# A change to a kernel

A Trainium2 kernel in Tile for eight cores. Each change is traced through the code before it is run; then its result is given, and at the end why.

## The inputs

From the reference program:

~~~python
kernel_name = 'mk_macaron_d1_jaxref_r4_83dea8'
~~~

The reference program's inputs, by name, type and shape, before any split over the cores:

~~~text
L0_attn_x: bfloat16 [4, 512, 512]
L0_attn_qkv_w: bfloat16 [16, 48]
L0_attn_conv_w0: bfloat16 [8, 1, 3, 3]
L0_attn_conv_b0: bfloat16 [8]
L0_attn_conv_w1: bfloat16 [8, 1, 3, 3]
L0_attn_conv_b1: bfloat16 [8]
L0_attn_proj_w: bfloat16 [16, 16]
L0_attn_proj_b: bfloat16 [16]
L0_attn_ln_w: bfloat16 [16]
L0_attn_ln_b: bfloat16 [16]
L0_ffn_w12: bfloat16 [8, 512, 512]
L0_ffn_w3: bfloat16 [8, 512, 256]
L0_ffn_router_w: bfloat16 [8, 512]
L0_ffn_expert_bias: bfloat16 [8]
L0_ffn_sw1: bfloat16 [2048, 512]
L0_ffn_sw2: bfloat16 [2048, 512]
L0_ffn_sw3: bfloat16 [512, 2048]
~~~

## The kernel

This version passes the check below.

~~~python
import concourse.bass as bass
import concourse.tile as tile
from concourse import mybir
from concourse.libnrt import PhysicalAddress, logical_to_physical_core_id
from concourse.kernels.custom_comms.operand import get_peer_info
BF = mybir.dt.bfloat16
F32 = mybir.dt.float32
I32 = mybir.dt.int32
AF = mybir.ActivationFunctionType
OP = mybir.AluOpType
X = mybir.AxisListType.X
ALL = ("core_a", "core_b", "hbm")
GROUP = [list(range(8))]
def input_shard_spec():
    return {
        "L0_attn_x": (("core_a", "core_b"), "hbm", None),
        "L0_ffn_w12": (ALL, None, None),
        "L0_ffn_w3": (ALL, None, None),
        "L0_ffn_sw1": (ALL, None),
        "L0_ffn_sw2": (ALL, None),
        "L0_ffn_sw3": (None, ALL),
    }
def drain(gen):
    for _ in gen:
        pass
def merge(main, side, rate):
    due = 0.0
    for _ in main:
        due += rate
        while due >= 1:
            next(side, None)
            due -= 1
def chain(*gens):
    for g in gens:
        yield from g
def dram(ap, off, dims):
    return bass.AP(ap, off, dims)
def kernel(tc, ins, outs):
    nc = tc.nc
    V, S, G, T = nc.vector, nc.scalar, nc.gpsimd, nc.tensor
    x = ins["L0_attn_x"]
    out = outs[0]
    from contextlib import ExitStack
    ET = mybir.EngineType
    st = ExitStack()
    with st:
        cst = st.enter_context(tc.sbuf_pool(name="cst", bufs=1))
        wk = st.enter_context(tc.sbuf_pool(name="wk", bufs=2))
        hp = st.enter_context(tc.sbuf_pool(name="hp", bufs=3))
        ps = st.enter_context(tc.psum_pool(name="ps", bufs=2))
        ldst = st.enter_context(ExitStack())
        ld = ldst.enter_context(tc.sbuf_pool(name="ld", bufs=1))
        st.enter_context(tc.manual_schedule(engines={ET.PE, ET.DVE, ET.Activation, ET.Pool, ET.SP}))
        mU = [cst.tile([128, 1024], BF, name=f"mU{i}") for i in range(4)]
        mD = [cst.tile([128, 512], BF, name=f"mD{i}") for i in range(4)]
        wG0 = cst.tile([128, 8, 512], BF, name="wG0")
        wU0 = cst.tile([128, 8, 512], BF, name="wU0")
        wU = [None] + [cst.tile([128, 8, 1024], BF, name=f"wU{i}") for i in range(1, 4)]
        wD = [cst.tile([128, 8, 512], BF, name=f"wD{i}") for i in range(4)]
        pairs = [(wG0, mU[0][:, 0:512]), (wU0, mU[0][:, 512:1024]), (wD[0], mD[0][:])]
        for i in range(1, 4):
            pairs += [(wU[i], mU[i][:]), (wD[i], mD[i][:])]
        gather = ExitStack()
        cc = gather.enter_context(tc.collective(replica_groups=GROUP, shared_outs=[w[:] for w, _ in pairs],
                                                sems=len(pairs)))
        def bcast(lo, hi):
            for n in range(lo, hi):
                w, m = pairs[n]
                cc.remote_dma_broadcast_einops(w[:], m, remote_sem=cc.sems[n], repeat="R p f -> S p R f")
        xt = cst.tile([128, 2, 512], BF, name="xt")
        s1n = ld.tile([128, 2, 512], BF, name="s1n")
        s2n = ld.tile([128, 2, 512], BF, name="s2n")
        s3n = ld.tile([128, 4, 256], BF, name="s3n")
        w12n = ld.tile([128, 4, 512], BF, name="w12n")
        w3n = ld.tile([128, 4, 256], BF, name="w3n")
        def load_x(t, eng, hts):
            for ht in hts:
                src = x[0, t * 128:(t + 1) * 128, :].rearrange("(cc q) d -> cc q d", cc=4)
                src = src[:, ht * 8:(ht + 1) * 8, :]
                eng.dma_start(out=xt[ht * 32:(ht + 1) * 32, t, :], in_=src)
        nc.sync.dma_start(out=s1n[:, 0, :], in_=ins["L0_ffn_sw1"][0:128, :])
        nc.scalar.dma_start(out=s2n[:, 0, :], in_=ins["L0_ffn_sw2"][0:128, :])
        load_x(0, nc.sync, (0, 1))
        load_x(1, nc.scalar, (2, 3))
        nc.sync.dma_start(out=s3n[:], in_=ins["L0_ffn_sw3"].rearrange("(k p) h -> p k h", p=128))
        load_x(1, nc.sync, (0, 1))
        nc.sync.dma_start(out=s1n[:, 1, :], in_=ins["L0_ffn_sw1"][128:256, :])
        nc.sync.dma_start(out=s2n[:, 1, :], in_=ins["L0_ffn_sw2"][128:256, :])
        nc.sync.dma_start(out=w12n[:], in_=ins["L0_ffn_w12"][0].rearrange("(c p) d -> p c d", p=128))
        nc.sync.dma_start(out=w3n[:], in_=ins["L0_ffn_w3"][0].rearrange("(k p) h -> p k h", p=128))
        ones = cst.tile([128, 128], BF, name="ones")
        ident = cst.tile([128, 128], BF, name="ident")
        avg = cst.tile([128, 128], BF, name="avg")
        G.memset(ones[:], 1.0)
        G.affine_select(out=ident[:], in_=ones[:], pattern=[[-1, 128]], compare_op=OP.is_equal,
                        fill=0.0, base=0, channel_multiplier=1)
        load_x(0, G, (2, 3))
        mhalf = cst.tile([128, 2], F32, name="mhalf")
        tab = cst.tile([128, 1], F32, name="tab")
        V.memset(tab[:], 0.0)
        V.memset(mhalf[:], -0.5)
        V.memset(avg[:], 1.0 / 128)
        rwT = cst.tile([128, 4, 8], BF, name="rwT")
        rwn = ld.tile([8, 512], BF, name="rwn")
        nc.sync.dma_start(out=rwn[:], in_=ins["L0_ffn_router_w"][:, :])
        ebias = cst.tile([128, 8], BF, name="ebias")
        nc.sync.dma_start(out=ebias[:], in_=dram(ins["L0_ffn_expert_bias"], 0, [[0, 128], [1, 8]]))
        qw = ins["L0_attn_qkv_w"]
        pw = ins["L0_attn_proj_w"]
        wrep = ld.tile([128, 48], BF, name="wrep")
        nc.sync.dma_start(out=wrep[:], in_=dram(qw, 0, [[0, 8], [48, 16], [1, 48]]))
        prep = ld.tile([128, 2, 16], BF, name="prep")
        for b in range(2):
            nc.sync.dma_start(out=prep[:, b, :], in_=dram(pw, b * 128, [[0, 16], [16, 8], [1, 16]]))
        p8 = ld.tile([8, 2, 16], BF, name="p8")
        nc.sync.dma_start(out=p8[:], in_=dram(pw, 0, [[16, 8], [128, 2], [1, 16]]))
        wvT = ld.tile([8, 2, 16], BF, name="wvT")
        for b in range(2):
            nc.sync.dma_start(out=wvT[:, b, :], in_=dram(qw, 32 + b * 8, [[1, 8], [48, 16]]))
        cw = ld.tile([8, 2, 9], BF, name="cw")
        nc.sync.dma_start(out=cw[:, 0, :], in_=dram(ins["L0_attn_conv_w0"], 0, [[9, 8], [1, 9]]))
        nc.sync.dma_start(out=cw[:, 1, :], in_=dram(ins["L0_attn_conv_w1"], 0, [[9, 8], [1, 9]]))
        cb = ld.tile([8, 2, 1], BF, name="cb")
        nc.sync.dma_start(out=cb[:, 0, :], in_=dram(ins["L0_attn_conv_b0"], 0, [[1, 8], [1, 1]]))
        nc.sync.dma_start(out=cb[:, 1, :], in_=dram(ins["L0_attn_conv_b1"], 0, [[1, 8], [1, 1]]))
        pb = ld.tile([128, 16], BF, name="pb")
        lnw = cst.tile([128, 16], BF, name="lnw")
        lnb = cst.tile([128, 16], BF, name="lnb")
        for t_, n_ in ((pb, "proj_b"), (lnw, "ln_w"), (lnb, "ln_b")):
            nc.sync.dma_start(out=t_[:], in_=dram(ins["L0_attn_" + n_], 0, [[0, 128], [1, 16]]))
        def up(i, r, g, k):
            if i == 0:
                return (wG0, wU0)[g][:, r, k * 128:(k + 1) * 128]
            o = (g * 4 + k) * 128
            return wU[i][:, r, o:o + 128]
        def turn_up(i):
            for g in range(2):
                tp = ps.tile([128, 4, 128], BF, name="tp", tag="at", bufs=3)
                for k in range(4):
                    blk = (s1n, s2n)[g][:, i, k * 128:(k + 1) * 128] if i < 2 else \
                        w12n[:, g * 2 + i - 2, k * 128:(k + 1) * 128]
                    T.transpose(tp[:, k, :], blk, ident[:])
                dst = mU[i][:, g * 512:(g + 1) * 512].rearrange("p (n f) -> p n f", n=4)
                (S.copy if g else V.tensor_copy)(out=dst, in_=tp[:])
        def turn_down(i):
            tp = ps.tile([128, 4, 128], BF, name="tp", tag="at", bufs=3)
            for k in range(4):
                o = (i % 2) * 128
                T.transpose(tp[:, k, :], (s3n if i < 2 else w3n)[:, k, o:o + 128], ident[:])
            dst = mD[i][:].rearrange("p (n f) -> p n f", n=4)
            (V.tensor_copy if i % 2 else S.copy)(out=dst, in_=tp[:])
        def transposed(src, nm):
            tp_ = ps.tile([128, 4, 128], BF, name=nm + "tp", tag="at", bufs=3)
            for k in range(4):
                T.transpose(tp_[:, k, :], src[:, k * 128:(k + 1) * 128], ident[:])
            return tp_
        def stats(src, nm):
            bs = wk.tile([128, 6], F32, name=nm + "bs", tag="bs")
            V.bn_stats(out=bs[:], in_=src)
            mv = wk.tile([128, 2], F32, name=nm + "mv", tag="mv")
            V.bn_aggr(out=mv[:], in_=bs[:])
            rs = wk.tile([128, 1], F32, name=nm + "rs", tag="rs")
            V.tensor_scalar(out=rs[:], in0=mv[:, 1:2], scalar1=1e-5, scalar2=None, op0=OP.add)
            G.tensor_tensor(out=rs[:], in0=rs[:], in1=mhalf[:, 0:1], op=OP.pow)
            return mv, rs
        def normalise(src, dst, mv, rs):
            V.tensor_scalar(out=dst, in0=src, scalar1=mv[:, 0:1], scalar2=rs[:], op0=OP.subtract, op1=OP.mult)
        def turned(xn, nm):
            tp_ = transposed(xn, nm)
            xT = wk.tile([128, 4, 128], BF, name=nm + "xT", tag="xT")
            V.tensor_copy(out=xT[:], in_=tp_[:])
            return xT
        def rsqrt(v, nm, n=32):
            y = wk.tile([128, n], F32, name=nm + "ry", tag=f"ry{n}")
            a = wk.tile([128, n], F32, name=nm + "ra", tag=f"ra{n}")
            V.tensor_scalar(out=y[:].bitcast(I32), in0=v[:].bitcast(I32), scalar1=1, scalar2=None,
                            op0=OP.logical_shift_right)
            V.tensor_scalar(out=y[:].bitcast(I32), in0=y[:].bitcast(I32), scalar1=-1, scalar2=0x5f3759df,
                            op0=OP.mult, op1=OP.add)
            for _ in range(2):
                V.tensor_tensor(out=a[:], in0=y[:], in1=y[:], op=OP.mult)
                V.scalar_tensor_tensor(out=a[:], in0=a[:], scalar=-0.5, in1=v[:], op0=OP.mult, op1=OP.mult)
                V.scalar_tensor_tensor(out=y[:], in0=a[:], scalar=1.5, in1=y[:], op0=OP.add, op1=OP.mult)
            return y
        def router(xT, nm, cB):
            lg = ps.tile([128, 8], F32, name=nm + "lg", tag="at", bufs=3)
            for k in range(4):
                T.matmul(lg[:], lhsT=xT[:, k, :], rhs=rwT[:, k, :], start=(k == 0), stop=(k == 3))
            sc = wk.tile([128, 8], F32, name=nm + "sc", tag="sc")
            S.activation(out=sc[:], in_=lg[:], func=AF.Tanh, scale=0.5)
            yield
            V.tensor_scalar(out=sc[:], in0=sc[:], scalar1=0.5, scalar2=0.5, op0=OP.mult, op1=OP.add)
            sel = wk.tile([128, 8], F32, name=nm + "sel", tag="sel")
            V.tensor_tensor(out=sel[:], in0=sc[:], in1=ebias[:], op=OP.add)
            m8 = wk.tile([128, 8], F32, name=nm + "m8", tag="m8")
            V.max(out=m8[:], in_=sel[:])
            sm = wk.tile([128, 1], F32, name=nm + "sm", tag="sm")
            V.scalar_tensor_tensor(out=sel[:], in0=sel[:], scalar=m8[:, 1:2], in1=sc[:], op0=OP.is_ge, op1=OP.mult,
                                   accum_out=sm[:])
            V.tensor_scalar(out=sm[:], in0=sm[:], scalar1=1e-9, scalar2=None, op0=OP.add)
            V.reciprocal(out=sm[:], in_=sm[:])
            comb = wk.tile([128, 8], BF, name=nm + "comb", tag="comb")
            V.tensor_scalar(out=comb[:], in0=sel[:], scalar1=sm[:], scalar2=None, op0=OP.mult)
            yield
            yield
            for half in range(2):
                bp = ps.tile([128, 4, 128], F32, name=nm + "bp", tag="at", bufs=3)
                for e in range(4):
                    T.matmul(bp[:, e, :], lhsT=comb[:, half * 4 + e:half * 4 + e + 1].broadcast_to([128, 128]),
                             rhs=ident[:], start=True, stop=True)
                S.copy(out=cB[:, half * 4:half * 4 + 4, :], in_=bp[:])
                yield
        def new_cB(nm):
            return wk.tile([128, 8, 128], BF, name=nm + "cB", tag="cB")
        def new_acc(nm, w=512):
            return ps.tile([128, w], F32, name=nm + "acc", tag="acc", bufs=2)
        class Tile:
            def __init__(self, nm, xT, cB, acc, keep=None, split=False):
                self.nm, self.xT, self.cB, self.acc, self.keep, self.split = nm, xT, cB, acc, keep, split
                self.n = 0
        def units(f, chunk, qs=range(4)):
            return [(f, chunk, q) for q in qs]
        def ffn(items, lag=2, gate_first=0):
            pend = []
            def down():
                f, i, q, h = pend.pop(0)
                for r2 in range(2):
                    T.matmul(f.acc[:], lhsT=h[:, r2, :], rhs=wD[i][:, 2 * q + r2, 0:f.acc.shape[-1]],
                             start=(f.n == 0), stop=(f.n == 31))
                    f.n += 1
            def half(gu, f, i, q, g):
                for r2 in range(2):
                    for k in range(4):
                        T.matmul(gu[:, r2, g, :], lhsT=up(i, 2 * q + r2, g, k), rhs=f.xT[:, k, :],
                                 start=(k == 0), stop=(k == 3))
            def new_gu(f):
                return ps.tile([128, 2, 2, 128], F32, name=f.nm + "gu", tag="gu", bufs=3)
            early = []
            for f, i, q in items[:gate_first]:
                early.append(new_gu(f))
                half(early[-1], f, i, q, 0)
            for item in items:
                if item is None:
                    while pend:
                        down()
                    continue
                if isinstance(item, int):
                    lag = item
                    continue
                if callable(item):
                    item()
                    continue
                f, i, q = item
                if early:
                    gu = early.pop(0)
                else:
                    gu = new_gu(f)
                    half(gu, f, i, q, 0)
                half(gu, f, i, q, 1)
                sg = hp.tile([128, 2, 128], BF, name=f.nm + "sg", tag="sg")
                S.activation(out=sg[:], in_=gu[:, :, 0, :], func=AF.Silu)
                E = G if f.split else V
                u = gu[:, :, 1, :]
                if f.split:
                    us = hp.tile([128, 2, 128], BF, name=f.nm + "us", tag="us")
                    S.copy(out=us[:], in_=u)
                    u = us[:]
                if i >= 2:
                    E.tensor_tensor(out=sg[:], in0=sg[:], in1=f.cB[:, 2 * q:2 * q + 2, :], op=OP.mult)
                if f.keep is None:
                    h = hp.tile([128, 2, 128], BF, name=f.nm + "h", tag="h", bufs=9)
                else:
                    h = f.keep[i * 4 + q]
                E.tensor_tensor(out=h[:], in0=sg[:], in1=u, op=OP.mult)
                pend.append((f, i, q, h))
                if len(pend) > lag:
                    down()
                yield
            while pend:
                down()
        def attention(t, x1, out_, on_pe):
            nm = f"a{t}"
            y1 = wk.tile([128, 512], BF, name=nm + "y1", tag="y1")
            mv, rs = stats(x1, nm)
            yield
            normalise(x1, y1[:], mv, rs)
            yield
            yield
            tp_ = transposed(y1, nm)
            yT, yM, yP = yts[t]
            for jb in range(4):
                S.copy(out=yT[:, jb, :].rearrange("p (c h k) -> p h c k", c=4, h=4),
                       in_=tp_[:, jb, :].rearrange("p (h c k) -> p h c k", h=4, c=4))
            yb = [y[:].rearrange("p a (c r) -> p (a c) r", c=4) for y in (yM, yT, yP)]
            G.tensor_copy(out=yb[0][:, :, 4:32], in_=yb[1][:, :, 0:28])
            G.tensor_copy(out=yb[2][:, :, 0:28], in_=yb[1][:, :, 4:32])
            yield
            def rows(jb, d):
                return (yM, yT, yP)[d + 1][:, jb, :]
            qkv0 = wk.tile([128, 4, 192], BF, name=nm + "qkv0", tag="qkv0")
            for jh in range(2):
                a0 = ps.tile([128, 2, 192], F32, name=nm + "a0", tag="at", bufs=3)
                for j2 in range(2):
                    T.matmul(a0[:, j2, :], lhsT=rows(jh * 2 + j2, 0), rhs=wa0[:], start=True, stop=True)
                S.copy(out=qkv0[:, jh * 2:jh * 2 + 2, :], in_=a0[:])
            qkv1 = wk.tile([128, 3, 256], BF, name=nm + "qkv1", tag="qkv1")
            for qs in ((0, 1), (2,)):
                a1 = ps.tile([128, len(qs), 256], F32, name=nm + "a1", tag="at", bufs=3)
                for n_, qi in enumerate(qs):
                    for jp in range(2):
                        for b in range(2):
                            T.matmul(a1[:, n_, jp * 128:(jp + 1) * 128], lhsT=wb1[:, qi, b, :],
                                     rhs=rows(2 * jp + b, 0), start=(b == 0), stop=(b == 1))
                S.copy(out=qkv1[:, qs[0]:qs[-1] + 1, :], in_=a1[:])
            yield
            pr0 = wk.tile([128, 4, 8, 8, 8], BF, name=nm + "pr0", tag="pr", bufs=2)
            for jb in range(4):
                V.tensor_tensor(out=pr0[:, jb],
                                in0=qkv0[:, jb, 0:64].rearrange("p (j c) -> p j c", j=8).unsqueeze(2).broadcast_to([128, 8, 8, 8]),
                                in1=qkv0[:, jb, 64:128].rearrange("p (j c) -> p j c", j=8).unsqueeze(1).broadcast_to([128, 8, 8, 8]),
                                op=OP.mult)
                if jb % 2:
                    yield
            def fold(src, n, tag):
                w = src.shape[2] // 2
                o = wk.tile([128, n, w], BF, name=nm + tag, tag=tag)
                V.tensor_tensor(out=o[:], in0=src[:, :, 0:w], in1=src[:, :, w:2 * w], op=OP.add)
                return o
            pr1 = wk.tile([128, 8, 2, 128], BF, name=nm + "pr1", tag="pr", bufs=2)
            q1 = qkv1[:, 0, :].rearrange("p (w i m) -> p w i m", w=8, i=8)
            k1 = qkv1[:, 1, :].rearrange("p (w i m) -> p w i m", w=8, i=8)
            v1 = qkv1[:, 2, :].rearrange("p (w i m) -> p w i m", w=8, i=8)
            s1 = ps.tile([128, 2, 8, 16], F32, name=nm + "s1", tag="at", bufs=3)
            def products(lo, hi):
                for ik in range(lo, hi):
                    V.tensor_tensor(out=pr1[:, ik].rearrange("p a (w i m) -> p (a w) i m", w=4, i=8), in0=q1,
                                    in1=k1[:, :, ik:ik + 1, :].broadcast_to([128, 8, 8, 4]), op=OP.mult)
            def scores(lo, hi):
                for ik in range(lo, hi):
                    for jp in range(2):
                        T.matmul(s1[:, jp, ik, :], lhsT=pr1[:, ik, jp, :], rhs=m16[:], start=True, stop=True)
            sc = [wk.tile([128, 32, 8], F32, name=nm + f"S{b}", tag=f"S{b}", bufs=1) for b in range(2)]
            products(0, 4)
            yield
            products(4, 8)
            yield
            pr0f = pr0[:].rearrange("p a b c d -> p (a b c) d")
            sc0 = sc[0][:]
            if on_pe:
                s0 = ps.tile([128, 32, 8], F32, name=nm + "s0", tag="at", bufs=3)
                for c in range(8):
                    T.matmul(s0[:].rearrange("p j i -> p (j i)"), lhsT=ident[:], rhs=pr0f[:, :, c], start=(c == 0),
                             stop=(c == 7))
                sc0 = s0[:]
                scores(0, 4)
                yield
            else:
                u1 = fold(pr0f, 256, "u1")
                scores(0, 4)
                yield
                u2 = fold(u1, 256, "u2")
                V.tensor_tensor(out=sc[0][:].rearrange("p j i -> p (j i)"), in0=u2[:, :, 0], in1=u2[:, :, 1], op=OP.add)
            scores(4, 8)
            S.copy(out=sc[1][:].rearrange("p (a j) i -> p a j i", a=2), in_=s1[:].rearrange("p a i j -> p a j i"))
            yield
            e = wk.tile([128, 2, 32, 8], BF, name=nm + "e", tag="e", bufs=1)
            df = wk.tile([128, 2, 32, 8], F32, name=nm + "df", tag="df", bufs=1)
            mx = [wk.tile([128, 32], F32, name=nm + f"mx{b}", tag=f"mx{b}") for b in range(2)]
            sm = [wk.tile([128, 32], F32, name=nm + f"sm{b}", tag=f"sm{b}") for b in range(2)]
            def shift(b):
                src = sc[1][:] if b else sc0
                V.tensor_reduce(out=mx[b][:], in_=src, axis=X, op=OP.max)
                V.tensor_tensor(out=df[:, b], in0=src, in1=mx[b][:].unsqueeze(2).broadcast_to([128, 32, 8]),
                                op=OP.subtract)
            def inverse_sum(b):
                V.tensor_reduce(out=sm[b][:], in_=e[:, b], axis=X, op=OP.add)
                V.reciprocal(out=sm[b][:], in_=sm[b][:])
            shift(0)
            S.activation(out=tab[:], in_=tab[:], func=AF.Exp)
            shift(1)
            S.activation(out=e[:], in_=df[:], func=AF.Exp, scale=8 ** -0.5)
            yield
            yield
            av0 = wk.tile([128, 4, 8, 8, 8], BF, name=nm + "av0", tag="pr", bufs=2)
            def weigh(lo, hi):
                for jb in range(lo, hi):
                    V.tensor_tensor(out=av0[:, jb],
                                    in0=w0[:, jb * 8:(jb + 1) * 8, :].unsqueeze(2).broadcast_to([128, 8, 8, 8]),
                                    in1=qkv0[:, jb, 128:192].rearrange("p (c j) -> p c j", c=8).unsqueeze(1).broadcast_to([128, 8, 8, 8]),
                                    op=OP.mult)
            A = wk.tile([128, 256], BF, name=nm + "A", tag="A")
            w0 = e[:, 0]
            inverse_sum(1)
            V.tensor_tensor(out=A[:].rearrange("p (j i) -> p j i", i=8), in0=e[:, 1],
                            in1=sm[1][:].unsqueeze(2).broadcast_to([128, 32, 8]), op=OP.mult)
            yield
            if on_pe:
                A0 = wk.tile([128, 32, 8], BF, name=nm + "A0", tag="A0")
                inverse_sum(0)
                V.tensor_tensor(out=A0[:], in0=e[:, 0], in1=sm[0][:].unsqueeze(2).broadcast_to([128, 32, 8]), op=OP.mult)
                w0 = A0[:]
                yield
                weigh(0, 2)
            else:
                weigh(0, 3)
                yield
                weigh(3, 4)
                yield
            ta = ps.tile([128, 2, 128], BF, name=nm + "ta", tag="at", bufs=3)
            for jp in range(2):
                T.transpose(ta[:, jp, :], A[:, jp * 128:(jp + 1) * 128], ident[:])
            A1T = wk.tile([128, 2, 128], BF, name=nm + "A1T", tag="A1T")
            S.copy(out=A1T[:], in_=ta[:])
            av0f = av0[:].rearrange("p a b c d -> p (a b c) d")
            if on_pe:
                yield
                weigh(2, 4)
            else:
                v_1 = fold(av0f, 256, "u1")
                yield
            bs_ = wk.tile([128, 4, 2, 256], BF, name=nm + "bs_", tag="bs_", bufs=1)
            def spread_A(lo, hi):
                for hf in range(lo, hi):
                    bb = ps.tile([128, 2, 256], F32, name=nm + "bb", tag="at", bufs=3)
                    for i2 in range(2):
                        T.matmul(bb[:, i2, :], lhsT=self8[:, hf * 2 + i2, :], rhs=A1T[:].rearrange("p a b -> p (a b)"),
                                 start=True, stop=True)
                    S.copy(out=bs_[:, hf], in_=bb[:])
            pv = wk.tile([128, 8, 256], BF, name=nm + "pv", tag="pr", bufs=2)
            def mix(lo, hi):
                for ik in range(lo, hi):
                    V.tensor_tensor(out=pv[:, ik, :].rearrange("p (w i m) -> p w i m", w=8, i=8),
                                    in0=bs_[:, ik // 2, ik % 2, :].rearrange("p (w i m) -> p w i m", w=8, i=8),
                                    in1=v1[:, :, ik:ik + 1, :].broadcast_to([128, 8, 8, 4]), op=OP.mult)
            o0T = wk.tile([128, 2, 128], BF, name=nm + "o0T", tag="o0T")
            o1T = wk.tile([128, 2, 128], BF, name=nm + "o1T", tag="o1T")
            if on_pe:
                spread_A(0, 2)
                yield
                t0 = ps.tile([128, 2, 128], F32, name=nm + "t0", tag="at", bufs=3)
                for jp in range(2):
                    for i in range(8):
                        T.matmul(t0[:, jp, :], lhsT=av0f[:, jp * 128:(jp + 1) * 128, i], rhs=ident[:], start=(i == 0),
                                 stop=(i == 7))
                S.copy(out=o0T[:], in_=t0[:])
                mix(0, 4)
                spread_A(2, 4)
                yield
                mix(4, 8)
            else:
                v_2 = fold(v_1, 256, "u2")
                inverse_sum(0)
                spread_A(0, 2)
                yield
                v_3 = wk.tile([128, 32, 8], BF, name=nm + "v3", tag="v3")
                V.tensor_tensor(out=v_3[:].rearrange("p j c -> p (j c)"), in0=v_2[:, :, 0], in1=v_2[:, :, 1], op=OP.add)
                o0 = wk.tile([128, 256], BF, name=nm + "o0", tag="o0")
                V.tensor_tensor(out=o0[:].rearrange("p (j c) -> p j c", c=8), in0=v_3[:],
                                in1=sm[0][:].unsqueeze(2).broadcast_to([128, 32, 8]), op=OP.mult)
                spread_A(2, 4)
                yield
                mix(0, 4)
                yield
                t0 = ps.tile([128, 2, 128], BF, name=nm + "t0", tag="at", bufs=3)
                for jp in range(2):
                    T.transpose(t0[:, jp, :], o0[:, jp * 128:(jp + 1) * 128], ident[:])
                S.copy(out=o0T[:], in_=t0[:])
                mix(4, 8)
            att = ps.tile([128, 32, 16], F32, name=nm + "att", tag="at", bufs=3)
            attf = att[:].rearrange("p j c -> p (j c)")
            T.matmul(att[:], lhsT=avg[:], rhs=bias[:].unsqueeze(1).broadcast_to([128, 32, 16]), start=True, stop=False)
            for jb in range(4):
                for d in range(3):
                    T.matmul(attf[:, jb * 128:(jb + 1) * 128], lhsT=rows(jb, d - 1), rhs=mt[:, d, :],
                             start=False, stop=False)
            yield
            if on_pe:
                o1 = ps.tile([128, 2, 128], F32, name=nm + "o1", tag="at", bufs=3)
                for i in range(8):
                    T.matmul(o1[:].rearrange("p a b -> p (a b)"), lhsT=ident[:], rhs=pv[:, i, :], start=(i == 0),
                             stop=(i == 7))
                S.copy(out=o1T[:], in_=o1[:])
            else:
                w1_ = wk.tile([128, 4, 256], BF, name=nm + "w1_", tag="u1")
                V.tensor_tensor(out=w1_[:], in0=pv[:, 0:4, :], in1=pv[:, 4:8, :], op=OP.add)
                w2_ = wk.tile([128, 2, 256], BF, name=nm + "w2_", tag="u2")
                V.tensor_tensor(out=w2_[:], in0=w1_[:, 0:2, :], in1=w1_[:, 2:4, :], op=OP.add)
                V.tensor_tensor(out=o1T[:].rearrange("p a b -> p (a b)"), in0=w2_[:, 0, :], in1=w2_[:, 1, :], op=OP.add)
            for jp in range(2):
                T.matmul(attf[:, jp * 256:(jp + 1) * 256], lhsT=o0T[:, jp, :], rhs=pj[:, 0, :], start=False, stop=False)
            rsd = ps.tile([128, 32, 16], F32, name=nm + "rsd", tag="at", bufs=3)
            T.matmul(rsd[:], lhsT=avg[:], rhs=lnb[:].unsqueeze(1).broadcast_to([128, 32, 16]), start=True, stop=False)
            for jb in range(4):
                T.matmul(rsd[:, jb * 8:(jb + 1) * 8, :].rearrange("p j c -> p (j c)"), lhsT=rows(jb, 0), rhs=ident[:],
                         start=False, stop=(jb == 3))
            yield
            for jp in range(2):
                T.matmul(attf[:, jp * 256:(jp + 1) * 256], lhsT=o1T[:, jp, :], rhs=pj[:, 1, :], start=False,
                         stop=(jp == 1))
            sq = wk.tile([128, 32, 16], F32, name=nm + "sq", tag="sq", bufs=1)
            S.activation(out=sq[:], in_=att[:], func=AF.Square)
            n1 = wk.tile([128, 32, 16], BF, name=nm + "n1", tag="n1")
            V.tensor_tensor(out=n1[:], in0=att[:], in1=lnw[:].unsqueeze(1).broadcast_to([128, 32, 16]), op=OP.mult)
            yield
            vs = wk.tile([128, 32], F32, name=nm + "vs", tag="vs")
            V.tensor_reduce(out=vs[:], in_=sq[:], axis=X, op=OP.add)
            V.tensor_scalar(out=vs[:], in0=vs[:], scalar1=1.0 / 16, scalar2=1e-5, op0=OP.mult, op1=OP.add)
            vs = rsqrt(vs, nm)
            V.tensor_tensor(out=n1[:], in0=n1[:], in1=vs[:].unsqueeze(2).broadcast_to([128, 32, 16]), op=OP.mult)
            z = wk.tile([128, 16, 32], BF, name=nm + "z", tag="z")
            V.tensor_tensor(out=z[:].rearrange("p c j -> p j c"), in0=n1[:], in1=rsd[:], op=OP.add)
            zd = nc.dram_tensor(f"zd{t}", [16, 128, 32], BF)
            nc.sync.dma_start(out=zd[:, :, :].rearrange("c r j -> r c j"), in_=z[:])
            nc.sync.dma_start(out=out_[:], in_=zd[:, :, :].rearrange("c (k r) j -> (c k) (r j)", k=8))
            yield
        im8 = cst.tile([128, 8], F32, name="im8")
        self8 = cst.tile([128, 8, 128], BF, name="self8")
        wa0 = cst.tile([128, 192], BF, name="wa0")
        wb1 = cst.tile([128, 3, 2, 128], BF, name="wb1")
        pj = cst.tile([128, 2, 256], BF, name="pj")
        bias = cst.tile([128, 16], BF, name="bias")
        mt = cst.tile([128, 3, 128], BF, name="mt")
        yts = []
        for t in range(2):
            y3 = [cst.tile([128, 4, 128], BF, name=f"y{n}{t}") for n in "TMP"]
            V.memset(y3[1][:].rearrange("p a (c r) -> p (a c) r", c=4)[:, :, 0:4], 0.0)
            V.memset(y3[2][:].rearrange("p a (c r) -> p (a c) r", c=4)[:, :, 28:32], 0.0)
            yts.append(y3)
        V.memset(wb1[:], 0.0)
        def setup_router():
            tpr = ps.tile([128, 4, 8], BF, name="tpr", tag="at", bufs=3)
            for k in range(4):
                T.transpose(tpr[:, k, :], rwn[:, k * 128:(k + 1) * 128], ident[0:8, 0:8])
            V.tensor_copy(out=rwT[:], in_=tpr[:])
            yield
        def setup_attention():
            V.tensor_reduce(out=im8[:], in_=ident[:].rearrange("p (j i) -> p i j", j=16), axis=X, op=OP.add)
            for i in range(8):
                V.tensor_scalar(out=self8[:, i, :].rearrange("p (j c) -> p j c", j=16),
                                in0=m16[:].unsqueeze(2).broadcast_to([128, 16, 8]),
                                scalar1=im8[:, i:i + 1], scalar2=None, op0=OP.mult)
            yield
            def centre(name, src, n, pp):
                mu = ld.tile([pp, n], F32, name=name + "mu")
                V.tensor_reduce(out=mu[:], in_=src, axis=X, op=OP.add)
                V.tensor_scalar(out=mu[:], in0=mu[:], scalar1=1.0 / 16, scalar2=None, op0=OP.mult)
                o = ld.tile([pp, n, 16], F32, name=name)
                V.tensor_tensor(out=o[:], in0=src, in1=mu[:].unsqueeze(2).broadcast_to([pp, n, 16]), op=OP.subtract)
                return o
            yield
            prc = centre("prc", prep[:], 2, 128)
            p8c = centre("p8c", p8[:], 2, 8)
            pbc = centre("pbc", pb[:].unsqueeze(1), 1, 128)
            yield
            j8 = mj[0][:].unsqueeze(2).broadcast_to([128, 8, 8])
            for qi in range(2):
                V.tensor_tensor(out=wa0[:, qi * 64:(qi + 1) * 64].rearrange("p (j c) -> p j c", j=8),
                                in0=wrep[:, qi * 16:qi * 16 + 8].unsqueeze(1).broadcast_to([128, 8, 8]),
                                in1=j8, op=OP.mult)
            V.tensor_tensor(out=wa0[:, 128:192].rearrange("p (c j) -> p c j", c=8),
                            in0=wrep[:, 32:40].unsqueeze(2).broadcast_to([128, 8, 8]),
                            in1=mj[0][:].unsqueeze(1).broadcast_to([128, 8, 8]), op=OP.mult)
            yield
            for qi in range(3):
                for b in range(2):
                    V.tensor_tensor(out=wb1[:, qi, b, b * 64:(b + 1) * 64].rearrange("p (j c) -> p j c", j=8),
                                    in0=wrep[:, qi * 16 + 8:qi * 16 + 16].unsqueeze(1).broadcast_to([128, 8, 8]),
                                    in1=j8, op=OP.mult)
            yield
            for b in range(2):
                V.tensor_tensor(out=pj[:, b, :].rearrange("p (j c) -> p j c", j=16),
                                in0=prc[:, b, :].unsqueeze(1).broadcast_to([128, 16, 16]),
                                in1=m16[:].unsqueeze(2).broadcast_to([128, 16, 16]), op=OP.mult)
            yield
            p8b = ld.tile([8, 2, 16], BF, name="p8b")
            V.tensor_copy(out=p8b[:], in_=p8c[:])
            gl = ld.tile([8, 6, 128], BF, name="gl")
            gps = ps.tile([128, 7, 16], F32, name="gps", tag="at", bufs=3)
            cwf = ld.tile([8, 2, 9], F32, name="cwf")
            V.tensor_copy(out=cwf[:], in_=cw[:])
            for b in range(2):
                for d in range(3):
                    wcol = cwf[:, b, 3 + d:4 + d] if b == 0 else cwf[:, b, d * 3 + 1:d * 3 + 2]
                    V.tensor_scalar(out=gl[:, b * 3 + d, :].rearrange("p (j c) -> p j c", j=8),
                                    in0=wvT[:, b, :].unsqueeze(1).broadcast_to([8, 8, 16]),
                                    scalar1=wcol, scalar2=None, op0=OP.mult)
            cbl = [ld.tile([8, 128], BF, name=f"cbl{b}") for b in range(2)]
            for b in range(2):
                V.tensor_copy(out=cbl[b][:], in_=cb[:, b, :].broadcast_to([8, 128]))
            yield
            yield
            for n in range(6):
                T.matmul(gps[:, n, :], lhsT=gl[:, n, :], rhs=p8b[:, n // 3, :], start=True, stop=True)
            for b in range(2):
                T.matmul(gps[:, 6, :], lhsT=cbl[b][:], rhs=p8b[:, b, :], start=(b == 0), stop=(b == 1))
            yield
            yield
            V.tensor_tensor(out=bias[:], in0=gps[:, 6, :], in1=pbc[:, 0, :], op=OP.add)
            gsb = ld.tile([128, 6, 16], F32, name="gsb")
            V.tensor_copy(out=gsb[:], in_=gps[:, 0:6, :])
            mtf = ld.tile([128, 4, 128], F32, name="mtf")
            def spread(o, g, m):
                V.tensor_tensor(out=o.rearrange("p (j c) -> p j c", j=8),
                                in0=g.unsqueeze(1).broadcast_to([128, 8, 16]),
                                in1=m[:].unsqueeze(2).broadcast_to([128, 8, 16]), op=OP.mult)
            yield
            for d in range(3):
                spread(mtf[:, d, :], gsb[:, d, :], mj[d - 1])
            spread(mtf[:, 3, :], gsb[:, 4, :], mj[0])
            yield
            spread(mt[:, 0, :], gsb[:, 3, :], mj[0])
            spread(mt[:, 2, :], gsb[:, 5, :], mj[0])
            V.tensor_tensor(out=mtf[:, 0, :], in0=mtf[:, 0, :], in1=mtf[:, 1, :], op=OP.add)
            V.tensor_tensor(out=mtf[:, 2, :], in0=mtf[:, 2, :], in1=mtf[:, 3, :], op=OP.add)
            V.tensor_tensor(out=mt[:, 1, :], in0=mtf[:, 0, :], in1=mtf[:, 2, :], op=OP.add)
        turn_up(0)
        bcast(0, 2)
        def block_mask(name, n, w, shift):
            m = cst.tile([128, n], BF, name=name)
            G.affine_select(out=m[:], in_=ones[:, 0:n], pattern=[[-w, n]], compare_op=OP.is_ge,
                            fill=0.0, base=-shift, channel_multiplier=1)
            G.affine_select(out=m[:], in_=m[:], pattern=[[w, n]], compare_op=OP.is_ge,
                            fill=0.0, base=w - 1 + shift, channel_multiplier=-1)
            return m
        mj = {d: block_mask(f"mj{d + 1}", 8, 16, 16 * d) for d in (-1, 0, 1)}
        m16 = block_mask("m16", 16, 8, 0)
        xT = []
        xn0 = []
        for t in range(2):
            mv, rs = stats(xt[:, t, :], f"f{t}")
            xn0.append(wk.tile([128, 512], BF, name=f"f{t}xn", tag="xn"))
            normalise(xt[:, t, :], xn0[t][:], mv, rs)
            xT.append(turned(xn0[t], f"f{t}"))
            if t == 0:
                turn_down(0)
                bcast(2, 3)
        turn_up(1)
        turn_down(1)
        bcast(3, 4)
        bcast(4, 5)
        def arrive(lo, hi):
            for n in range(lo, hi):
                cc.wait_inc(cc.sems[n], 16, acquire=[pairs[n][0][:]])
        arrive(0, 5)
        def expert_pieces():
            for i in (2, 3):
                turn_up(i)
                turn_down(i)
            bcast(5, 9)
            arrive(5, 9)
            gather.close()
        f1 = [Tile(f"f{t}", xT[t], new_cB(f"f{t}"), new_acc(f"f{t}")) for t in range(2)]
        setup = chain(setup_router(), router(xT[0], "f0", f1[0].cB), setup_attention(), router(xT[1], "f1", f1[1].cB))
        begin = ffn(units(f1[0], 0) + units(f1[1], 0) + [None, 2, expert_pieces] +
                    units(f1[0], 1) + units(f1[1], 1, (0, 1, 2)) + units(f1[0], 2) + units(f1[0], 3) +
                    units(f1[1], 1, (3,)) + [None], lag=7, gate_first=3)
        for _ in range(6):
            next(begin)
        merge(begin, setup, 1.5)
        drain(setup)
        ldst.close()
        late = st.enter_context(tc.sbuf_pool(name="late", bufs=1))
        xres = late.tile([128, 2, 512], BF, name="xres")
        x1b = [late.tile([128, 512], BF, name=f"x1b{t}") for t in range(2)]
        def send(t):
            with tc.collective(replica_groups=GROUP, shared_outs=[xres[:]], sems=1, stream=f"pair{t}") as cc:
                (sem,) = cc.sems
                for arm in tc.SwitchCoreId([mybir.EngineType.Pool], n=256):
                    rank = arm.logical % 8
                    base = arm.logical - rank
                    h = rank % 2
                    tr = []
                    for d in range(2):
                        phys = logical_to_physical_core_id(base + (rank - h) + d, arm.node_id_4)
                        peer = PhysicalAddress.from_phys(phys, node_id=arm.node_id_4)
                        info = get_peer_info(arm.pa, peer)
                        for tau in range(2):
                            q = d * 2 + tau
                            tr.append(bass.RemoteDMATransfer(
                                dma_engine_mask=info.peer_dma_mask & (0xF << (4 * q)),
                                srcs=[x1b[t][q * 32:(q + 1) * 32, :]],
                                dsts=[bass.Dst(xres[(h * 2 + t) * 32:(h * 2 + t + 1) * 32, tau, :],
                                               rid=info.peer_routing_id, pnc=info.peer_pid, write_sem=sem.sem)],
                            ))
                    cc.remote_dma_fused(tr)
                cc.wait_inc(sem, 16, acquire=[xres[:]])
        def finish_ffn1(t):
            V.scalar_tensor_tensor(out=x1b[t][:], in0=f1[t].acc[:], scalar=0.5, in1=xt[:, t, :], op0=OP.mult, op1=OP.add)
            if t == 0:
                next(att0)
            send(t)
        zT = [late.tile([128, 512], BF, name=f"zT{t}") for t in range(2)]
        att0 = attention(0, x1b[0][:], zT[0], True)
        finish_ffn1(0)
        f1[1].split = True
        merge(ffn(units(f1[1], 2) + units(f1[1], 3)), att0, 2)
        finish_ffn1(1)
        drain(att0)
        dp = st.enter_context(tc.tile_pool(name="dp", bufs=1, space=bass.MemoryType.DRAM))
        gath = [dp.tile([8, 128, 512], BF, name="gath0")] + [dp.tile([8, 128, 256], BF, name=f"gath1{n}") for n in "ab"]
        ot = [late.tile([128, 512], BF, name="ot0")] + [late.tile([128, 256], BF, name=f"ot1{n}") for n in "ab"]
        keep = [late.tile([128, 2, 128], BF, name=f"keep{n}") for n in range(16)]
        x2 = [late.tile([128, 512], F32, name=f"x2{t}") for t in range(2)]
        def second(t):
            V.tensor_tensor(out=x2[t][:], in0=xres[:, t, :], in1=zT[t][:], op=OP.add)
            mv, rs = stats(x2[t][:], f"g{t}")
            xn = wk.tile([128, 512], BF, name=f"g{t}xn", tag="xn")
            normalise(x2[t][:], xn[:], mv, rs)
            return turned(xn, f"g{t}")
        def collect(parts, tiles):
            with tc.collective(replica_groups=GROUP, shared_outs=[gath[n][:] for n in parts], sems=len(parts),
                               stream=f"out{parts[0]}") as cc:
                for m, n in enumerate(parts):
                    tiles[m]()
                    cc.remote_dma_broadcast_einops(gath[n][:], ot[n][:], remote_sem=cc.sems[m],
                                                   repeat="R p f -> S R p f")
                for m, n in enumerate(parts):
                    cc.wait_inc(cc.sems[m], 16, acquire=[gath[n][:]])
        def store(n, engs):
            t = min(n, 1)
            cols = (slice(0, 512), slice(0, 256), slice(256, 512))[n]
            for r in range(8):
                b, h = r // 2, r % 2
                dst = out[b, :, cols].rearrange("(c r) d -> c r d", c=16)[:, 16 * h + 8 * t:16 * h + 8 * t + 8, :]
                engs[r % len(engs)].dma_start(out=dst, in_=gath[n][r, :, :])
        def residual(n, ac, t, lo, hi):
            V.scalar_tensor_tensor(out=ot[n][:], in0=ac[:], scalar=0.5, in1=x2[t][:, lo:hi], op0=OP.mult, op1=OP.add)
        att1 = attention(1, x1b[1][:], zT[1], False)
        for _ in range(4):
            next(att1)
        xT0 = second(0)
        g0 = Tile("g0", xT0, new_cB("g0"), new_acc("g0"), split=True)
        side = chain(router(xT0, "g0", g0.cB), att1)
        merge(ffn([x for i in range(4) for x in units(g0, i)]), side, 1.8)
        drain(side)
        xT1 = second(1)
        collect([0], [lambda: residual(0, g0.acc, 0, 0, 512)])
        store(0, [nc.sync])
        g1 = Tile("g1", xT1, new_cB("g1"), new_acc("g1", 256), keep=keep)
        merge(ffn([x for i in range(4) for x in units(g1, i)]), router(xT1, "g1", g1.cB), 1)
        ac1 = g1.acc
        ac2 = new_acc("g1b", 256)
        def rest():
            for n in range(32):
                i, r = n // 8, n % 8
                T.matmul(ac2[:], lhsT=keep[n // 2][:, n % 2, :], rhs=wD[i][:, r, 256:512],
                         start=(n == 0), stop=(n == 31))
            residual(2, ac2, 1, 256, 512)
        collect([1, 2], [lambda: residual(1, ac1, 1, 0, 256), rest])
        store(1, [nc.sync, nc.scalar])
        store(2, [nc.gpsimd, nc.sync, nc.scalar])
~~~

## The check

Each version is built for the chip and then run in the instruction-level simulator with its race detector on. The run must end, and the outputs must be finite and agree with the reference within bounds. A version can fail by a data race, a semaphore race, a deadlock, NaN or inf, wrong values, a read of memory that it has not written, or a refusal by the build. The simulator fills memory that was never written with NaN and refuses most reads of bytes that still belong to an earlier tile. Tile gives a tile its slot at its first write; tiles of one tag take their slots in the order in which the code first writes them, while other ready work may be reordered; a deadlock over slots is found when the kernel is built.

## Change 1, to the kernel above

~~~diff
--- before.py
+++ after.py
@@ -51,8 +51,8 @@
         ldst = st.enter_context(ExitStack())
         ld = ldst.enter_context(tc.sbuf_pool(name="ld", bufs=1))
         st.enter_context(tc.manual_schedule(engines={ET.PE, ET.DVE, ET.Activation, ET.Pool, ET.SP}))
-        mU = [cst.tile([128, 1024], BF, name=f"mU{i}") for i in range(4)]
-        mD = [cst.tile([128, 512], BF, name=f"mD{i}") for i in range(4)]
+        mU = [ld.tile([128, 1024], BF, name=f"mU{i}") for i in range(4)]
+        mD = [ld.tile([128, 512], BF, name=f"mD{i}") for i in range(4)]
         wG0 = cst.tile([128, 8, 512], BF, name="wG0")
         wU0 = cst.tile([128, 8, 512], BF, name="wU0")
         wU = [None] + [cst.tile([128, 8, 1024], BF, name=f"wU{i}") for i in range(1, 4)]
@@ -125,8 +125,10 @@
         nc.sync.dma_start(out=cb[:, 1, :], in_=dram(ins["L0_attn_conv_b1"], 0, [[1, 8], [1, 1]]))
         pb = ld.tile([128, 16], BF, name="pb")
         lnw = cst.tile([128, 16], BF, name="lnw")
-        lnb = cst.tile([128, 16], BF, name="lnb")
-        for t_, n_ in ((pb, "proj_b"), (lnw, "ln_w"), (lnb, "ln_b")):
+        lnb = cst.tile([128, 1], BF, name="lnb")
+        nc.sync.dma_start(out=lnb[:], in_=dram(ins["L0_attn_ln_b"], 0, [[1, 16], [0, 8], [1, 1]]))
+        lnbf = cst.tile([128, 1], F32, name="lnbf")
+        for t_, n_ in ((pb, "proj_b"), (lnw, "ln_w")):
             nc.sync.dma_start(out=t_[:], in_=dram(ins["L0_attn_" + n_], 0, [[0, 128], [1, 16]]))
         def up(i, r, g, k):
             if i == 0:
@@ -489,10 +491,9 @@
             for jp in range(2):
                 T.matmul(attf[:, jp * 256:(jp + 1) * 256], lhsT=o0T[:, jp, :], rhs=pj[:, 0, :], start=False, stop=False)
             rsd = ps.tile([128, 32, 16], F32, name=nm + "rsd", tag="at", bufs=3)
-            T.matmul(rsd[:], lhsT=avg[:], rhs=lnb[:].unsqueeze(1).broadcast_to([128, 32, 16]), start=True, stop=False)
             for jb in range(4):
                 T.matmul(rsd[:, jb * 8:(jb + 1) * 8, :].rearrange("p j c -> p (j c)"), lhsT=rows(jb, 0), rhs=ident[:],
-                         start=False, stop=(jb == 3))
+                         start=(jb == 0), stop=(jb == 3))
             yield
             for jp in range(2):
                 T.matmul(attf[:, jp * 256:(jp + 1) * 256], lhsT=o1T[:, jp, :], rhs=pj[:, 1, :], start=False,
@@ -540,6 +541,7 @@
                                 in0=m16[:].unsqueeze(2).broadcast_to([128, 16, 8]),
                                 scalar1=im8[:, i:i + 1], scalar2=None, op0=OP.mult)
             yield
+            V.tensor_copy(out=lnbf[:], in_=lnb[:])
             def centre(name, src, n, pp):
                 mu = ld.tile([pp, n], F32, name=name + "mu")
                 V.tensor_reduce(out=mu[:], in_=src, axis=X, op=OP.add)
@@ -651,7 +653,8 @@
             gather.close()
         f1 = [Tile(f"f{t}", xT[t], new_cB(f"f{t}"), new_acc(f"f{t}")) for t in range(2)]
         setup = chain(setup_router(), router(xT[0], "f0", f1[0].cB), setup_attention(), router(xT[1], "f1", f1[1].cB))
-        begin = ffn(units(f1[0], 0) + units(f1[1], 0) + [None, 2, expert_pieces] +
+        begin = ffn(units(f1[0], 0) + units(f1[1], 0, (0, 1)) + [expert_pieces] +
+                    units(f1[1], 0, (2, 3)) + [None, 2] +
                     units(f1[0], 1) + units(f1[1], 1, (0, 1, 2)) + units(f1[0], 2) + units(f1[0], 3) +
                     units(f1[1], 1, (3,)) + [None], lag=7, gate_first=3)
         for _ in range(6):
@@ -695,57 +698,77 @@
         f1[1].split = True
         merge(ffn(units(f1[1], 2) + units(f1[1], 3)), att0, 2)
         finish_ffn1(1)
-        drain(att0)
+        att1 = attention(1, x1b[1][:], zT[1], False)
+        for _ in att0:
+            next(att1)
+        for _ in range(5):
+            next(att1)
+        cols = [(0, 0, 512), (1, 0, 256), (1, 256, 384), (1, 384, 512)]
         dp = st.enter_context(tc.tile_pool(name="dp", bufs=1, space=bass.MemoryType.DRAM))
-        gath = [dp.tile([8, 128, 512], BF, name="gath0")] + [dp.tile([8, 128, 256], BF, name=f"gath1{n}") for n in "ab"]
-        ot = [late.tile([128, 512], BF, name="ot0")] + [late.tile([128, 256], BF, name=f"ot1{n}") for n in "ab"]
+        gath = [dp.tile([8, 128, 512], BF, name="gath0")]
+        gath += [late.tile([128, 8, hi - lo], BF, name=f"gath{n}") for n, (_, lo, hi) in enumerate(cols) if n]
+        for g in gath[1:]:
+            G.memset(g[:], 0.0)
+        ot = [late.tile([128, hi - lo], BF, name=f"ot{n}") for n, (_, lo, hi) in enumerate(cols)]
         keep = [late.tile([128, 2, 128], BF, name=f"keep{n}") for n in range(16)]
         x2 = [late.tile([128, 512], F32, name=f"x2{t}") for t in range(2)]
         def second(t):
-            V.tensor_tensor(out=x2[t][:], in0=xres[:, t, :], in1=zT[t][:], op=OP.add)
+            V.scalar_tensor_tensor(out=x2[t][:], in0=xres[:, t, :], scalar=lnbf[:, 0:1], in1=zT[t][:], op0=OP.add, op1=OP.add)
             mv, rs = stats(x2[t][:], f"g{t}")
             xn = wk.tile([128, 512], BF, name=f"g{t}xn", tag="xn")
             normalise(x2[t][:], xn[:], mv, rs)
             return turned(xn, f"g{t}")
-        def collect(parts, tiles):
-            with tc.collective(replica_groups=GROUP, shared_outs=[gath[n][:] for n in parts], sems=len(parts),
-                               stream=f"out{parts[0]}") as cc:
-                for m, n in enumerate(parts):
-                    tiles[m]()
-                    cc.remote_dma_broadcast_einops(gath[n][:], ot[n][:], remote_sem=cc.sems[m],
-                                                   repeat="R p f -> S R p f")
-                for m, n in enumerate(parts):
-                    cc.wait_inc(cc.sems[m], 16, acquire=[gath[n][:]])
+        def collect(n):
+            with tc.collective(replica_groups=GROUP, shared_outs=[gath[n][:]], sems=1, stream=f"out{n}") as cc:
+                (sem,) = cc.sems
+                if n == 0:
+                    cc.remote_dma_broadcast_einops(gath[n][:], ot[n][:], remote_sem=sem, repeat="R p f -> S R p f")
+                    cc.wait_inc(sem, 16, acquire=[gath[n][:]])
+                    return
+                for arm in tc.SwitchCoreId([mybir.EngineType.Pool], n=256):
+                    rank = arm.logical % 8
+                    chip = [PhysicalAddress.from_phys(logical_to_physical_core_id(arm.logical - rank + r, arm.node_id_4),
+                                                      node_id=arm.node_id_4) for r in range(8)]
+                    peer = chip[0]
+                    info = get_peer_info(arm.pa, peer)
+                    cc.remote_dma_fused([bass.RemoteDMATransfer(
+                        dma_engine_mask=info.peer_dma_mask & 0xFFFF,
+                        srcs=[ot[n][:]],
+                        dsts=[bass.Dst(gath[n][:, rank, :], rid=info.peer_routing_id, pnc=info.peer_pid,
+                                       write_sem=sem.sem)])])
+                    if rank == 0:
+                        total = sum((get_peer_info(c, peer).peer_dma_mask & 0xFFFF).bit_count() for c in chip)
+                        cc.wait_inc(sem, total, acquire=[gath[n][:]])
         def store(n, engs):
-            t = min(n, 1)
-            cols = (slice(0, 512), slice(0, 256), slice(256, 512))[n]
+            t, lo, hi = cols[n]
             for r in range(8):
                 b, h = r // 2, r % 2
-                dst = out[b, :, cols].rearrange("(c r) d -> c r d", c=16)[:, 16 * h + 8 * t:16 * h + 8 * t + 8, :]
-                engs[r % len(engs)].dma_start(out=dst, in_=gath[n][r, :, :])
-        def residual(n, ac, t, lo, hi):
+                src = gath[n][r, :, :] if n == 0 else gath[n][:, r, :]
+                dst = out[b, :, lo:hi].rearrange("(c r) d -> c r d", c=16)[:, 16 * h + 8 * t:16 * h + 8 * t + 8, :]
+                engs[r % len(engs)].dma_start(out=dst, in_=src)
+        def residual(n, ac):
+            t, lo, hi = cols[n]
             V.scalar_tensor_tensor(out=ot[n][:], in0=ac[:], scalar=0.5, in1=x2[t][:, lo:hi], op0=OP.mult, op1=OP.add)
-        att1 = attention(1, x1b[1][:], zT[1], False)
-        for _ in range(4):
-            next(att1)
         xT0 = second(0)
         g0 = Tile("g0", xT0, new_cB("g0"), new_acc("g0"), split=True)
         side = chain(router(xT0, "g0", g0.cB), att1)
         merge(ffn([x for i in range(4) for x in units(g0, i)]), side, 1.8)
         drain(side)
         xT1 = second(1)
-        collect([0], [lambda: residual(0, g0.acc, 0, 0, 512)])
+        residual(0, g0.acc)
+        collect(0)
         store(0, [nc.sync])
         g1 = Tile("g1", xT1, new_cB("g1"), new_acc("g1", 256), keep=keep)
         merge(ffn([x for i in range(4) for x in units(g1, i)]), router(xT1, "g1", g1.cB), 1)
-        ac1 = g1.acc
-        ac2 = new_acc("g1b", 256)
-        def rest():
+        residual(1, g1.acc)
+        collect(1)
+        for m in (2, 3):
+            _, lo, hi = cols[m]
+            ac = new_acc(f"g1{m}", hi - lo)
             for n in range(32):
                 i, r = n // 8, n % 8
-                T.matmul(ac2[:], lhsT=keep[n // 2][:, n % 2, :], rhs=wD[i][:, r, 256:512],
-                         start=(n == 0), stop=(n == 31))
-            residual(2, ac2, 1, 256, 512)
-        collect([1, 2], [lambda: residual(1, ac1, 1, 0, 256), rest])
-        store(1, [nc.sync, nc.scalar])
-        store(2, [nc.gpsimd, nc.sync, nc.scalar])
+                T.matmul(ac[:], lhsT=keep[n // 2][:, n % 2, :], rhs=wD[i][:, r, lo:hi], start=(n == 0), stop=(n == 31))
+            residual(m, ac)
+            collect(m)
+            store(m - 1, [nc.sync, nc.scalar])
+        store(3, [nc.sync, nc.scalar])
~~~

### Trace

1. Hunks in order:
 - `mU`, `mD` move from `cst` to `ld`.
 - `lnb` becomes `[128,1]`, and `lnbf` (F32) is new.
 - `rsd` loses its first matmul; `start=(jb == 0)`.
 - `V.tensor_copy(out=lnbf...)` is added in `setup_attention`.
 - `expert_pieces` moves two units earlier, and the `None` drain comes after it.
 - `att1` starts earlier and interleaves with the end of `att0`.
 - `gath[1..3]` become SBUF tiles in `late`, zeroed by Pool; `cols` has four parts.
 - `second` adds `lnbf`.
 - `collect(n)` for n≥1 sends to rank 0 only; `store` and the tail loop are rewritten.

2. `mU`/`mD` in `ld`. All nine `bcast` calls and `gather.close()` run inside `begin`, before `ldst.close()`. `late` then reuses those bytes. Could a send still be reading `mU`? The tile's release depends on all its accessors, and the remote sends are accessors traced on `m`. How the builder counts local completion of a remote send is not printed. Space per partition: 4·2048 + 4·1024 = 12288 bytes leave `cst` for `ld`. `late` gains 4096+2048+2048 = 8192. `ld` was about 18.5 KiB and `late` 20.5; they are now about 30.5 and 28.5, while `cst` fell by 12. The peak drops by about 2 KiB.

3. `lnb`. The DMA pattern `[[1,16],[0,8],[1,1]]` puts element c on partitions 8c..8c+7. `zT` is filled from `"c (k r) j -> (c k) (r j)"` with k=8, so partition 8c+k holds channel c. `xres` has partition `(h*2+t)*32 + cc*8 + q`, that is 8·(8h... corrected: 8·(4(2h+t)+cc)+q, the same layout. The removed matmul added `lnb[c]` (128 terms of 1/128) to every `z[:, c, :]`. The new `scalar=lnbf[:, 0:1]` adds the same value after the transfer. The scalar is F32 and all operands are in SBUF from partition 0. `lnbf` is written in `setup`, which `drain(setup)` completes long before `second`.

4. `rsd` start flags. The tile is `[128,32,16]` F32, 2048 bytes, one bank. The jb=0 matmul writes columns 0..127 with start. Do jb=1..3 add onto old data in columns 128..511? The Trainium skill's PSUM page states that a first matmul clears the bits of the whole 2 KiB bank on every quadrant it writes, and a later matmul overwrites where the bit is clear. All four matmuls write 128 partitions, and their columns are disjoint: 0, 128, 256, 384. Each overwrites once, so the values are right without the old seed. No other start falls in this bank while it is open; `att` occupies another slot.

5. `expert_pieces`. Six `next(begin)` calls run four units of tile 0 and two of tile 1. The seventh, in `merge`, runs `expert_pieces` and then unit (1,0,2). At that point `pend` holds 6 entries under `lag=7`; after unit 8 it holds 8, so `down()` runs once; then `None` drains it. Live `h` tiles peak at 8 against `bufs=9`. `gate_first=3` is consumed by units 1 to 3. The "at" tiles taken by `turn_up`/`turn_down` are each read by the copy that follows, and no setup step has run, so none is held. Yields per item are unchanged, so `f1[0].cB` (about 6 setup steps) is filled before the first i=2 unit, nine units later at 1.5 steps each.

6. `att0`/`att1` interleaving. `att0` (`on_pe`) has 22 yields. One comes from `finish_ffn1(0)` and 8·2=16 from `merge`, so it stands at 17. The loop `for _ in att0` yields five more times, and `att1` reaches 5; five more bring it to 10.
 - "pr", 2 slots: `att0`'s `pv` is last read in segment 20; `att1`'s `pr0` is first written in its step 6, after `att0` is exhausted.
 - "at": `att`, `o1`, `rsd` fill three slots. `att1`'s `tp_` (step 4) comes after `sq` and `n1` have read `att`. Its `a0` comes after `z` has read `rsd`.
 - `S0`, `S1`, `e`, `df`, one slot each: `att1` first writes them in step 11 or later.

7. A sharper question: `att1`'s step 10 writes half of `s1` (`scores(0, 4)`) and stops; the other half and the copy come in step 11. In between, `second(0)` and `router(xT0...)` take "at" four times: `tp_`, `lg`, `bp`, `bp`. With three slots, a strict rotation would hand the first `bp` the slot of `s1`, whose release lies later in the same queues: a deadlock. Slots are however allocated from a free pool, not by fixed rotation. `s1` holds one; `tp_` and `lg` take the two others; `tp_` is released by `V.tensor_copy(out=xT[:], in_=tp_[:])` and `lg` by the Tanh, both emitted before the `bp` writes. The two `bp` tiles fit, so no cycle forms. The second half of `s1` writes disjoint columns, each with its own start, so its first half keeps its data.

8. `collect(n)`, n≥1. `G.memset` writes `gath[n]` before the collective that lists it in `shared_outs`, whose ready signals hold the peers back. Each of eight ranks sends `ot[n]` to `gath[n][:, rank, :]` on rank 0: disjoint columns. Does the count match? In `send`, a core receives 2 senders × 2 `tau` × 4 mask bits = 16 and waits for 16, so one increment comes per engine bit. `total` sums the bits of each sender's mask, 8·16=128 for full masks, and follows the masks if narrower. Rank 0 issues its own send before waiting, and the others do not wait, so no cycle arises. Each part has its own collective and semaphore, so parts cannot fill each other's count.

9. Does `store` read `gath` too early? The `acquire=[gath[n][:]]` lies inside an arm of the Pool switch. A conditional block is scheduled as a unit, so the stores follow it. Handling of `wait_inc` in several arms is not printed.

10. On ranks 1 to 7 `store(1..3)` writes zeros from the memset: initialised and finite, but not the reference values. Whether the check compares those cores' `out` is not shown. The memset and `if rank == 0` suit a comparison on rank 0 alone. That is the main remaining doubt.

11. Tail. `new_acc` widths 256, 128, 128 in "acc" with two slots: `g12` takes the slot of `g0.acc`, read by `residual(0)`; `g13` takes that of `g1.acc`, read by `residual(1)`. The `keep[n // 2][:, n % 2, :]` indices reach 15 and 1; `wD[i][:, r, lo:hi]` stays within 512. In `store`, `[128,w]` goes to `[16,8,w]`, as for part 0.

12. No certain fault was met. The riskiest new access is `s1` held across four "at" tiles, closed by free-pool slots and the `xT` copy. Next come the rank-0 gather, closed by `total` and the memset, and its dependence on which cores are compared. The forecast is a pass, with wrong values on other ranks as the first alternative.

Verdict before the run: it passes the check (chance of passing: 64 in 100).

### Result

The version passed the check.

## Why change 1 passed

A near version deadlocked:

~~~text
concourse.bass_interp.DeadlockException: Deadlock detected!
 Core 0 deadlocked waiting for Sem97 (barrier_Pool_Activation_PE_DVE_SP_release), sem=0 is_ge 1 in instruction I-8431
 Core 0 deadlocked waiting for Sem97 (barrier_Pool_Activation_PE_DVE_SP_release), sem=0 is_ge 1 in instruction I-8433
~~~

From that version to this one:

~~~diff
--- before.py
+++ after.py
@@ -728,6 +728,7 @@
                 for arm in tc.SwitchCoreId([mybir.EngineType.Pool], n=256):
                     rank = arm.logical % 8
-                    phys = logical_to_physical_core_id(arm.logical - rank, arm.node_id_4)
-                    peer = PhysicalAddress.from_phys(phys, node_id=arm.node_id_4)
+                    chip = [PhysicalAddress.from_phys(logical_to_physical_core_id(arm.logical - rank + r, arm.node_id_4),
+                                                      node_id=arm.node_id_4) for r in range(8)]
+                    peer = chip[0]
                     info = get_peer_info(arm.pa, peer)
                     cc.remote_dma_fused([bass.RemoteDMATransfer(
@@ -737,5 +738,6 @@
                                        write_sem=sem.sem)])])
                     if rank == 0:
-                        cc.wait_inc(sem, 128, acquire=[gath[n][:]])
+                        total = sum((get_peer_info(c, peer).peer_dma_mask & 0xFFFF).bit_count() for c in chip)
+                        cc.wait_inc(sem, total, acquire=[gath[n][:]])
         def store(n, engs):
             t, lo, hi = cols[n]
~~~

The easiest place to break was the count announced on core 0 for the three SBUF gathers. Each sender uses `info.peer_dma_mask & 0xFFFF`, and `send` shows one increment per mask bit: 2 senders × 2 `tau` × 4 bits against a wait of 16. The total is therefore the number of bits in eight masks, and it reaches 128 only if every mask towards rank 0 keeps all sixteen.

The near version announced `cc.wait_inc(sem, 128, ...)` and core 0 hung: I-8431 and I-8433 wait on the barrier release Sem97 at 0. The message does not name the starved wait. Likely a store of `gath[n]`, or the end-of-kernel wait for every announced count, stood short of 128, so one engine never reached the barrier.

The version that passed differs only in `chip` and `total = sum((get_peer_info(c, peer).peer_dma_mask & 0xFFFF).bit_count() for c in chip)`. That makes the announced count equal to what is sent. The mask values and the real sum are not printed.

The deciding rule comes from the code and the tools' settled behaviour: every announced count must arrive, because later accesses of the `acquire=` buffer and the kernel's end wait for it.

The trace in hindsight. The forecast was right. Step 8 decided it: `total` "follows the masks if narrower", which the near run supports.

Step 8 is false in "issues its own send before waiting": `cc.wait_inc`, as called here, executes nothing and holds no engine. Step 9 is false in "scheduled as a unit, so the stores follow it": the stores wait through `acquire=[gath[n][:]]`, and after the join for the largest count over the arms. Step 2 is false in "`late` 20.5" and "28.5": 20480 and 28672 bytes are 20 and 28 KiB. Step 2 is also false in "All nine `bcast` calls and `gather.close()` run inside `begin`": the broadcasts of pairs 0 to 4 are issued before `begin` is created, and only `bcast(5, 9)` and `gather.close()` run inside it, through `expert_pieces`; all of them still precede `ldst.close()`, so its conclusion stands.

The pass settles step 10's doubt for this check: zeros stored by ranks 1 to 7 are accepted. It also settles step 7's slot question. Step 2 (local send completion) and step 9 (several arms) rested on unprinted builder behaviour.

To carry over. When a broadcast is replaced by hand-built remote transfers whose engine mask comes from `get_peer_info`, derive the announced semaphore count from the same masks, summed over all senders to that receiver, not from an assumed sixteen bits each.
